# A change to a kernel

A Trainium2 kernel in raw Bass. Each change is traced through the code before it is run; then its result is given, and at the end why.

## The inputs

From the reference program:

~~~python
kernel_name = 'mk_xattn_ffn_d1_seqx_r2_e5b600'
~~~

The reference program's inputs, by name, type and shape:

~~~text
x: float32 [16, 224, 512]
ctx_768: float32 [16, 750, 384]
mask_BxS2_bk0: bool [16, 750]
L0_xattn_W_q: float32 [512, 512]
L0_xattn_W_k: float32 [384, 512]
L0_xattn_W_v: float32 [384, 512]
L0_xattn_W_o: float32 [512, 512]
L0_xattn_b_o: float32 [512]
L0_ffn_Wr: float32 [512, 8]
L0_ffn_W1: float32 [8, 512, 2048]
L0_ffn_W2: float32 [8, 2048, 512]
~~~

## The kernel

This version passes the check below. Parts that the changes do not touch are left out, as marked.

~~~python
from contextlib import ExitStack
import concourse.bass as bass
from concourse import mybir
F32 = mybir.dt.float32
F32R = mybir.dt.float32r
I32 = mybir.dt.int32
U32 = mybir.dt.uint32
U8 = mybir.dt.uint8
ALU = mybir.AluOpType
ACT = mybir.ActivationFunctionType
AX = mybir.AxisListType
B, S, D = 16, 224, 512
SK, DC = 750, 384
H, DH = 8, 64
E, F = 8, 2048
NTOK = B * S
CAP = 1120
R = 112
NT = NTOK // R
KC = 125
NKEY = 2 * KC
DCH, CCH = D // 128, DC // 128
HP = H // 2
# ... lines 24 to 26 left out
NPAIR = B // 2
TP = 4
# ... lines 29 to 34 left out
def f32(ap):
    return ap.bitcast(F32)
# ... lines 37 to 39 left out
def held(engine, passed, sem, value):
    engine.wait_ge(sem, value)
    engine.sem_inc(passed, 1)
def preamble(nc, T, A):
    with ExitStack() as ctx:
# ... lines 45 to 47 left out
        sem = lambda n: ctx.enter_context(nc.semaphore(n))
# ... lines 49 to 52 left out
        def _(sp):
            sp.dma_start(mrow[:], A["mask"]).then_inc(mask_in, 16)
            load_front(sp, T, A, 0)
            sp.dma_start(T["bias"][:], A["bo"].rearrange("(a n) -> a n", a=1).partition_broadcast(R)).then_inc(b_in, 16)
# ... lines 57 to 59 left out
        def _(pool):
            pool.memset(T["ident"][:], 0.0).then_inc(cleared, 1)
# ... lines 62 to 68 left out
        def _(dve):
# ... lines 70 to 82 left out
        def _(pe):
# ... lines 84 to 86 left out
def load_front(sp, T, A, p):
    x = A["x"].rearrange("(q t r) d -> q r t d", t=TP, r=R)[bass.ds(p, 1)]
    sp.dma_start(T["x_sb"][:], x.rearrange("o r t d -> (o r) t d")).then_inc(T["x_in"], 16)
    for b in range(2):
        c = A["ctx"].rearrange("(q b) (c r) d -> q b r c d", b=2, r=KC)[bass.ds(p, 1)]
        sp.dma_start(T["c_sb"][:, 2 * b:2 * b + 2, :],
                     c[:, b, :, SK // KC - 2:SK // KC, :].rearrange("o r c d -> (o r) c d")).then_inc(T["c_in"], 16)
def clear_dump_rows(sp, T, A):
# ... lines 95 to 139 stand in the diff
    return out
def attention_short(nc, T, A):
    with ExitStack() as ctx:
        def sb(name, shape, dt=F32):
            return ctx.enter_context(nc.sbuf_tensor(name, shape, dt))
        def psum(name):
            return ctx.enter_context(nc.psum_tensor(name, [128, 512], F32))
        def sem(name):
            return ctx.enter_context(nc.semaphore(name))
        x_sb, c_sb, x_in, c_in = T["x_sb"], T["c_sb"], T["x_in"], T["c_in"]
        m_sb, mb = sb("m_sb", [R, 2, NKEY], U8), sb("mask_bias", [R, 2, NKEY])
        xr = sb("x_res", [R, TP, D])
        xn2 = sb("xn2", [R, TP, D])
# ... lines 153 to 157 left out
        P = sb("probs", [R, 4, 2, NKEY])
        pT = [sb(f"pT_{k}", [KC, 2, 2 * S], F32R) for k in ("hi", "lo")]
        oT = [sb(f"oT_{k}", [128, HP, TP * R], F32R) for k in ("hi", "lo")]
# ... lines 161 to 163 left out
        ring_slots = [w_raw[:, 0, :], w_raw[:, 1, :]] + [idle[:, i * D:(i + 1) * D] for i in range(DCH * TP * R // D)]
        NS = len(ring_slots)
        lgT = sb("lgT", [E, TP * R])
        nmax, ssum, rsum = sb("nmax", [R, 4, 2]), sb("ssum", [R, 4, 2]), sb("rsum", [R, 4, 2])
        st1, mv1, rs1 = sb("st1", [R, TP, 6]), sb("mv1", [R, TP, 2]), sb("rs1", [R, TP])
        st2, mv2, rs2 = sb("st2", [R, TP, 6]), sb("mv2", [R, TP, 2]), sb("rs2", [R, TP])
        psS, psT = [psum("psS0"), psum("psS1")], [psum("psT0"), psum("psT1")]
        psO, psJ = [psum("psO0"), psum("psO1")], [psum("psJ0"), psum("psJ1")]
        m_in, xr_in = sem("m_in"), sem("xr_in")
        x2_out, xn2_out = sem("x2_out"), sem("xn2_out")
        proj_mm, proj_hi, proj_done = sem("proj_mm"), sem("proj_hi"), sem("proj_done")
        s_mm, masked, exped, recip, normed = sem("s_mm"), sem("masked"), sem("exped"), sem("recip"), sem("normed")
        t_mm, pt_hi, pt_lo = sem("t_mm"), sem("pt_hi"), sem("pt_lo")
        o_mm, o_hi, o_lo = sem("o_mm"), sem("o_hi"), sem("o_lo")
        st1_done, var1, eps1, rs1_done, xn_done = sem("st1_done"), sem("var1"), sem("eps1"), sem("rs1_done"), sem("xn_done")
        st2_done, var2, eps2, rs2_done, xn2_done = sem("st2_done"), sem("var2"), sem("eps2"), sem("rs2_done"), sem("xn2_done")
        biased, lg_copied, lg_t, mbias, zeros = sem("biased"), sem("lg_copied"), sem("lg_t"), sem("mbias"), sem("zeros")
        passed = sem("passed")
        w_in, w_hi, w_lo = [sem(f"w_in{i}") for i in range(NS)], sem("w_hi_done"), sem("w_lo_done")
        rows = lambda ap, p, t=TP: ap.rearrange("(q t r) d -> q r t d", t=t, r=R)[bass.ds(p, 1)].rearrange("o r t d -> (o r) t d")
# ... lines 184 to 234 stand in the diff
                pool.wait_ge(var_sem, n)
                nc.gpsimd.tensor_tensor(rs, mv, T["eps"][0:R, 0:cols], ALU.add).then_inc(e_sem, 1)
                pool.wait_ge(e_sem, n)
# ... lines 238 to 270 stand in the diff
                    nc.scalar.activation(cT[0][:, i, :], src[:, 0:TP * KC], ACT.Copy).then_inc(proj_hi, 1)
                elif kind == "v":
                    nc.scalar.activation(v_sb[0][:, i, :, 0:64], v_half(src, 0), ACT.Copy)
                    nc.scalar.activation(v_sb[0][:, i, :, 128:192], v_half(src, 1), ACT.Copy).then_inc(proj_hi, 1)
                elif kind == "q":
                    nc.scalar.activation(qz[0][0][0:64, i % 2, :], src[0:64, 0:TP * R], ACT.Copy)
# ... lines 277 to 286 stand in the diff
                            e = nc.scalar.activation(P[:, i % 4, it, :], P[:, i % 4, it, :], ACT.Exp,
                                                     bias=nmax[:, i % 4, it:it + 1], scale=-1.0,
                                                     accum_out=ssum[:, i % 4, it:it + 1])
                        e.then_inc(exped, 1)
                    elif kind == "t":
# ... lines 292 to 321 stand in the diff
                    a, h, o = src[:, 0:TP * KC], cT[0][:, i, :], cT[1][:, i, :]
                elif kind == "v":
                    nc.vector.tensor_tensor(v_sb[1][:, i, :, 0:64], v_half(src, 0), f32(v_sb[0][:, i, :, 0:64]), ALU.subtract)
                    a, h, o = v_half(src, 1), v_sb[0][:, i, :, 128:192], v_sb[1][:, i, :, 128:192]
                elif kind == "q":
                    nc.vector.tensor_tensor(qz[0][1][0:64, i % 2, :], src[0:64, 0:TP * R], f32(qz[0][0][0:64, i % 2, :]), ALU.subtract)
                    a, h, o = src[64:128, 0:TP * R], qz[1][0][64:128, i % 2, :], qz[1][1][64:128, i % 2, :]
                else:
                    a, h, o = src[:, 0:TP * KC], kT[0][:, i % 2, :], kT[1][:, i % 2, :]
                nc.vector.tensor_tensor(o, a, f32(h), ALU.subtract).then_inc(proj_done, 1)
            def front_stats(n, t):
                if t == 0:
                    dve.wait_ge(x_in, 16 * n)
                s = nc.vector.bn_stats(st1[:, t, :], x_sb[:, t, :])
                if t == TP - 1:
                    s.then_inc(st1_done, 1)
            def front_aggr(n):
                held(dve, passed, st1_done, n)
                for t in range(TP):
                    s = nc.vector.bn_aggr(mv1[:, t, :], st1[:, t, :])
                s.then_inc(var1, 1)
            def front_apply(n, t):
                if t == 0:
                    dve.wait_ge(rs1_done, n)
                s = nc.vector.tensor_scalar(x_sb[:, t, :], x_sb[:, t, :], mv1[:, t, 0:1], rs1[:, t:t + 1],
                                            ALU.subtract, ALU.mult)
                if t == TP - 1:
                    s.then_inc(xn_done, 1)
            def mask_bias(n):
# ... lines 351 to 377 stand in the diff
                        for it in range(2):
                            s = nc.vector.tensor_tensor_reduce(
# ... lines 380 to 418 stand in the diff
            for t in range(TP):
                front_apply(1, t)
# ... lines 421 to 441 stand in the diff
            def product(out, stationary, moving, n, first=True, last=True):
                for c in range(n):
                    for j, (a, b) in enumerate(((0, 0), (0, 1), (1, 0))):
                        mm = nc.tensor.matmul(out, stationary(a, c), moving(b, c), start=first and c == 0 and j == 0,
                                              stop=last and c == n - 1 and j == 2, skip_group_check=True)
                return mm
            def w(name):
# ... lines 449 to 465 stand in the diff
                        mm = nc.tensor.transpose(out[:, t * R:(t + 1) * R], x_sb[:, t, i * 128:(i + 1) * 128], ident[0:R, 0:R])
                elif kind == "fc":
                    pe.wait_ge(c_in, 32 * n)
# ... lines 469 to 509 stand in the diff
                            mm = product(psS[i % 2][0:R, it * NKEY:(it + 1) * NKEY],
                                         lambda k, c: qz[h][k][:, hp % 2, at:at + R],
                                         lambda k, c: kT[k][:, hp % 2, b * NKEY:(b + 1) * NKEY], 1)
# ... lines 513 to 519 stand in the diff
                                mm = nc.tensor.transpose(psT[i % 2][0:KC, c * S + it * R:c * S + (it + 1) * R],
                                                         P[:, i % 4, it, c * KC:(c + 1) * KC], ident[0:R, 0:R])
# ... lines 522 to 545 stand in the diff
    for h in range(H):
        out += [("q", h, 0), ("k", h, 0)]
        for it in range(2):
            out += [("s", h, it), ("pT", h, it), ("o", h, it)]
    for it in range(2):
        out += [("oT", 0, it), ("wo", 0, it), ("x2T", 0, it), ("lg", 0, it)]
    return out
def attention_general(nc, T, A):
    with ExitStack() as ctx:
        def sb(name, shape, dt=F32):
            return ctx.enter_context(nc.sbuf_tensor(f"g_{name}", shape, dt))
        def sem(name):
            return ctx.enter_context(nc.semaphore(f"g_{name}"))
        NK, HALF = SK // KC, SK // 2
        ORDER = general_order()
        w = sb("w", [128, WCH, D])
        wq, wk, wv, wo = (w[:, PARTS[name][0]:chunks_before(name), :] for name in ("wq", "wk", "wv", "wo"))
        x_sb, xr, xn2, c_sb = sb("x", [R, 2, D]), sb("xr", [R, 2, D]), sb("xn2", [R, 2, D]), sb("c", [KC, NK, DC])
        m_sb, mb, P = sb("m", [R, SK], U8), sb("mask_bias", [R, SK]), sb("probs", [R, SK])
        xT, cT = sb("xT", [128, DCH, 2 * R]), sb("cT", [128, CCH, SK])
        qT, kT, v_sb = sb("qT", [DH, 2 * R]), sb("kT", [DH, SK]), sb("v", [KC, NK, D])
        pT, o_sb, oT, x2T = sb("pT", [KC, NK, R]), sb("o", [R, 2, D]), sb("oT", [128, DCH, R]), sb("x2T", [128, DCH, R])
        nmin, ssum = sb("nmin", [R, 3]), sb("ssum", [R, 2])
        st, mv, rs = sb("st", [R, 2, 6]), sb("mv", [R, 2, 2]), sb("rs", [R, 2])
        ps = [ctx.enter_context(nc.psum_tensor(f"g_ps{i}", [128, 512], F32)) for i in range(2)]
        w_in, x_in, c_in, m_in, xr_in, out_done, xn2_out = (sem("w_in"), sem("x_in"), sem("c_in"), sem("m_in"), sem("xr_in"),
                                                            sem("out_done"), sem("xn2_out"))
        made, taken, step, masked, exped, normed = sem("made"), sem("taken"), sem("step"), sem("masked"), sem("exped"), sem("normed")
        passed = sem("passed")
        var, eps, rs_done, xn_done, x2_done, xn2_done = (sem("var"), sem("eps"), sem("rs_done"), sem("xn_done"), sem("x2_done"),
                                                         sem("xn2_done"))
# ... lines 577 to 580 left out
        def _(sp):
            sp.wait_ge(T["x_in"], 16)
            sp.wait_ge(T["c_in"], 32)
            for name, (at, n) in PARTS.items():
                sp.dma_start(w[:, at:at + n, :], A[name].rearrange("(c p) n -> p c n", p=128)).then_inc(w_in, 16)
            clear_dump_rows(sp, T, A)
            with sp.Fori(0, B) as b:
                rows = lambda ap: ap.rearrange("(q t r) d -> q r t d", t=2, r=R)[bass.ds(b, 1)].rearrange("o r t d -> (o r) t d")
                sp.wait_ge(taken, 1 + TAKEN * b)
                sp.dma_start(x_sb[:], rows(A["x"])).then_inc(x_in, 16)
                sp.dma_start(xr[:], rows(A["x"])).then_inc(xr_in, 16)
                sp.dma_start(c_sb[:], A["ctx"].rearrange("q (c r) d -> q r c d", r=KC)[bass.ds(b, 1)]
                             .rearrange("o r c d -> (o r) c d")).then_inc(c_in, 16)
                sp.dma_start(m_sb[:], A["mask"][bass.ds(b, 1), :].partition_broadcast(R)).then_inc(m_in, 16)
                sp.wait_ge(x2_done, 2 * b + 2)
                sp.dma_start(rows(A["out"][0:NTOK, :]), xr[:]).then_inc(out_done, 16)
                sp.wait_ge(xn2_done, 2 * b + 2)
                sp.dma_start(rows(A["xn2"]), xn2[:]).then_inc(xn2_out, 16)
# ... lines 599 to 601 left out
        def _(pool):
            def rstd(n, cols, v, r):
                pool.wait_ge(var, n)
                nc.gpsimd.tensor_tensor(r, v, T["eps"][0:R, 0:cols], ALU.add).then_inc(eps, 1)
                pool.wait_ge(eps, n)
                nc.gpsimd.tensor_tensor(r, r, T["mhalf"][0:R, 0:cols], ALU.pow).then_inc(rs_done, 1)
# ... lines 608 to 612 left out
        def _(act):
            with act.Fori(0, B) as b:
                for i in range(2 * H):
                    act.wait_ge(masked, 2 * H * b + i + 1)
                    nc.scalar.activation(P[:], P[:], ACT.Exp, bias=nmin[:, 2:3], scale=-1.0, accum_out=ssum[:, 0:1]).then_inc(exped, 1)
        @block.vector
        def _(dve):
            dve.sem_inc(taken, 1)
            with dve.Fori(0, B) as b:
# ... lines 622 to 634 left out
                for it in range(2):
                    nc.vector.tensor_scalar(x_sb[:, it, :], x_sb[:, it, :], mv[:, it, 0:1], rs[:, it:it + 1],
                                            ALU.subtract, ALU.mult).then_inc(xn_done, 1)
                dve.wait_ge(xr_in, 16 * b + 16)
                for it in range(2):
                    then(nc.vector.tensor_tensor(xr[:, it, :], xr[:, it, :], T["bias"][:], ALU.add))
                for n, (kind, i, it) in enumerate(ORDER):
# ... lines 642 to 645 left out
                    if kind == "xT":
                        last = nc.vector.tensor_copy(xT[:, i, :], ps[0][:, 0:2 * R])
                    elif kind == "cT":
                        nc.vector.tensor_copy(cT[:, i, 0:HALF], ps[0][:, 0:HALF])
                        last = nc.vector.tensor_copy(cT[:, i, HALF:SK], ps[1][:, 0:HALF])
# ... lines 651 to 657 left out
                    elif kind == "s":
# ... lines 659 to 663 left out
                        nc.vector.tensor_tensor(nmin[:, 2:3], nmin[:, 0:1], nmin[:, 1:2], ALU.min).then_inc(masked, 1)
# ... lines 665 to 676 left out
                    elif kind == "wo":
                        nc.vector.tensor_tensor(xr[:, it, :], ps[0][0:R, :], xr[:, it, :], ALU.add).then_inc(x2_done, 1)
# ... lines 679 to 682 left out
                        nc.vector.tensor_scalar(xn2[:, it, :], xr[:, it, :], mv[:, it, 0:1], rs[:, it:it + 1],
                                                ALU.subtract, ALU.mult).then_inc(xn2_done, 1)
# ... lines 685 to 687 left out
                        last = nc.vector.tensor_copy(T["logits"][:, :, bass.ds(2 * b + it, 1)].rearrange("p e o -> p (e o)"),
                                                     ps[0][0:R, 0:E])
                    if kind != "wo":
                        last.then_inc(taken, 1)
                assert done[0] == GSTEPS
        @block.tensor
        def _(pe):
# ... lines 695 to 699 left out
            pe.wait_ge(w_in, 64)
            with pe.Fori(0, B) as b:
                for n, (kind, i, it) in enumerate(ORDER):
                    pe.wait_ge(taken, 1 + TAKEN * b + sum(k != "wo" for k, _, _ in ORDER[:n]))
# ... lines 704 to 775 left out
def router(nc, T, A):
    with ExitStack() as ctx:
        def sb(name, shape, dt=F32):
            return ctx.enter_context(nc.sbuf_tensor(name, shape, dt))
        def sem(name):
            return ctx.enter_context(nc.semaphore(name))
# ... lines 782 to 787 left out
        ps = ctx.enter_context(nc.psum_tensor("count_ps", [128, 512], F32))
# ... lines 789 to 874 left out
        def sb(name, shape, dt=F32):
# ... lines 876 to 880 left out
        ge, above, tie, before = sb("ge", [R, E, NT]), sb("above", [R, E, NT]), sb("tie", [R, E, NT]), sb("before_t", [R, E, NT])
# ... lines 882 to 925 left out
            nc.tensor.matmul(ps[0:R, 0:E * NT], T["after"][:], flat(tie[:]), start=True, stop=False)
# ... lines 927 to 946 left out
        def sb(name, shape, dt=F32):
# ... lines 948 to 958 left out
        before, pos_i = T["before"], T["pos_i"]
# ... lines 960 to 1176 left out
                    mm = nc.tensor.transpose(psX[c % 2][:, at:at + m], xg[0:m, t, c * 128:(c + 1) * 128], T["ident"][0:m, 0:m])
# ... lines 1178 to 1222 left out
            nc.tensor.matmul(psI[0:R, 0:E * NT], T["after"][:], flat(T["keep"][:]), start=True, stop=False)
# ... lines 1224 to 1243 left out
        "ident": sb("ident", [128, 128]), "ones": sb("ones", [128, 1]), "mhalf": sb("mhalf", [128, TP]), "eps": sb("eps", [128, TP]),
# ... lines 1245 to 1264 left out
    T["w_in"] = [ctx.enter_context(nc.semaphore(f"w_in{i}")) for i in range(2)]
# ... lines 1266 to 1269 left out
    A = dict(x=x.rearrange("b s d -> (b s) d"), ctx=ctx, mask=mask.bitcast(U8).rearrange("(b k) -> b k", b=B), wq=wq, wk=wk, wv=wv, wo=wo,
             bo=bo, wr=wr, w1=w1, w2=w2, out=out)
    A["xn2"] = nc.dram_tensor("xn2_rows", [NTOK, D], F32, kind="Internal").ap()
    with ExitStack() as stack:
        T = persistent(nc, stack)
# ... lines 1275 to 1277 left out
            T["w_hi"], T["w_lo"] = sb("w_hi", [128, WCH, D], F32R), sb("w_lo", [128, WCH, D], F32R)
            T["bias"], T["wr"] = sb("bias", [R, D]), sb("wr", [128, DCH, E])
# ... lines 1280 to 1312 left out
~~~

## The check

Each version is built for the chip and then run in the instruction-level simulator with its race detector on. The run must end, and the outputs must be finite and agree with the reference within bounds. A version can fail by a data race, a semaphore race, a deadlock, NaN or inf, wrong values, a read of memory that it has not written, or a refusal by the build. The simulator fills memory that was never written with NaN and refuses most reads of bytes that still belong to an earlier tile. The race detector takes semaphore waits and drains, with what follows from them, as order. Queue order serves between TensorE's matmuls and transposes, except in the row-tile case below; on another engine it does not order a compute instruction's write after an earlier compute instruction's read, whatever the distance. It also counts as data races, when nothing orders them, two engines on one PSUM bank and 32-partition quadrant, reads included; two matmuls from different row tiles of one tiling mode into one bank and quadrant; and two Pool instructions in which different Q7 cores both read or both write the same 16 partitions, the cores being counted from each operand's start partition. A wait on an engine's compute instruction covers its earlier compute instructions. Most reads of SBUF or PSUM bytes last written under another tensor's name are refused, padding included.

## Change 1, to the kernel above

~~~diff
--- before.py
+++ after.py
@@ -95,45 +95,64 @@
     for a in range(CAPT):
         sp.dma_start(A["out"][NTOK + a * 128:NTOK + (a + 1) * 128, :].rearrange("r (a n) -> r a n", n=ZCOLS),
                      T["zrow"][:].unsqueeze(1).to_broadcast([128, D // ZCOLS, ZCOLS])).then_inc(T["dump_cleared"], 16)
-PARTS = {"wv": (0, CCH), "wq": (CCH, DCH), "wk": (CCH + DCH, CCH), "wo": (2 * CCH + DCH, DCH)}
+PARTS = {"wk": (0, CCH), "wq": (CCH, DCH), "wv": (CCH + DCH, CCH), "wo": (2 * CCH + DCH, DCH)}
 WCH = 2 * (CCH + DCH)
 def chunks_before(name):
     return PARTS[name][0] + PARTS[name][1]
-PRO_ORDER = [("fx", 0), ("fx", 1), ("fx", 2), ("fx", 3), ("fc", 0), ("fc", 1), ("fc", 2), ("v", 0), ("v", 1), ("q", 0), ("k", 0)]
-ITER_ORDER = [("v", 2), ("v", 3), ("q", 1), ("k", 1), ("q", 2), ("k", 2), ("q", 3), ("k", 3),
-              ("fx", 0), ("fx", 1), ("fx", 2), ("fx", 3), ("fc", 0), ("fc", 1), ("fc", 2), ("v", 0),
-              ("wo", 0), ("wo", 1), ("wo", 2), ("wo", 3), ("v", 1),
-              ("tt", 0), ("tt", 1), ("q", 0), ("tt", 2), ("tt", 3), ("k", 0), ("lg", 0)]
-SPLIT_AT = {("fc", 0): "wv", ("fc", 2): "wq", ("v", 1): "wk"}
-NPRO, NITER = len(PRO_ORDER), len(ITER_ORDER)
-SPLIT = ("fx", "fc", "v", "q", "k")
-HPRO = NPRO
-HITER = sum(k in SPLIT for k, _ in ITER_ORDER)
-LAST_ORDER = ITER_ORDER[:8] + [x for x in ITER_ORDER if x[0] in ("wo", "tt", "lg")]
 NU = 16
 LT = 3
-FRONT = [("fx", 0), ("fx", 1), ("fx", 2), ("fx", 3), ("fc", 0), ("fc", 1), ("fc", 2)]
-def steps(nxt):
-    out = [("s", 0), ("s", 1), ("v", 2), ("v", 3), ("s", 2)]
-    for u in range(3, NU):
-        if u in (3, 6, 10):
-            hp = {3: 1, 6: 2, 10: 3}[u]
-            out += [("q", hp), ("k", hp)]
-        out.append(("s", u))
-        out.append(("t", u - LT))
-        if u - LT - 1 >= 0:
-            out.append(("o", u - LT - 1))
-        if nxt and u > 10:
-            out.append(FRONT[u - 11])
-    out += [("t", 13), ("o", 12)] + FRONT[5:6] * nxt
-    out += [("t", 14), ("o", 13)] + FRONT[6:7] * nxt
-    out += [("t", 15), ("o", 14), ("o", 15)]
-    out += [("v", 0)] * nxt + [("wo", 0), ("wo", 1), ("wo", 2), ("wo", 3)]
-    out += [("v", 1)] * nxt + [("tt", 0), ("tt", 1)] + [("q", 0)] * nxt + [("tt", 2), ("tt", 3)]
-    out += [("k", 0)] * nxt + [("lg", 0)]
+PLACED = {
+    (0, "o"): [("q", 1)],
+    (1, "o"): [("k", 1), ("fs", 0), ("fs", 1)],
+    (2, "s"): [("v", 0)], (2, "o"): [("v", 1), ("fs", 2), ("fs", 3)],
+    (3, "t"): [("fa", 0)], (3, "o"): [("wo", 0)],
+    (4, "s"): [("wo", 1)], (4, "o"): [("fp", 0), ("v", 2)],
+    (5, "s"): [("v", 3)], (5, "o"): [("wo", 2), ("ap", 0)],
+    (6, "s"): [("fp", 1)], (6, "o"): [("wo", 3), ("ap", 1)],
+    (7, "s"): [("q", 2)], (7, "t"): [("ap", 2)], (7, "o"): [("k", 2)],
+    (8, "s"): [("ap", 3)], (8, "o"): [("q", 3), ("fp", 2)],
+    (9, "o"): [("k", 3), ("fp", 3)],
+    (10, "s"): [("tt", 0)], (10, "t"): [("fx", 0)], (10, "o"): [("tt", 1)],
+    (11, "s"): [("fx", 1)], (11, "t"): [("tt", 2)], (11, "o"): [("fx", 2)],
+    (12, "s"): [("tt", 3)], (12, "t"): [("fx", 3)], (12, "o"): [("fc", 0)],
+    (13, "s"): [("fc", 1)], (13, "t"): [("fc", 2)], (13, "o"): [("lg", 0)],
+    (14, "s"): [("lt", 0), ("q", 0)], (14, "o"): [("k", 0)],
+    (15, "s"): [("mb", 0)],
+}
+OF_PREVIOUS = ("wo", "ap", "tt", "lg", "lt")
+OF_NEXT = [("fx", 0), ("fx", 1), ("fx", 2), ("fx", 3), ("fc", 0), ("fc", 1), ("fc", 2), ("q", 0), ("k", 0),
+           ("fs", 0), ("fs", 1), ("fs", 2), ("fs", 3), ("fa", 0), ("fp", 0), ("fp", 1), ("fp", 2), ("fp", 3), ("mb", 0)]
+LAST_STEPS = [("t", -3), ("o", -4), ("t", -2), ("o", -3), ("wo", 0), ("t", -1), ("o", -2), ("wo", 1), ("o", -1), ("ap", 0),
+              ("wo", 2), ("ap", 1), ("tt", 0), ("wo", 3), ("ap", 2), ("tt", 1), ("ap", 3), ("tt", 2), ("tt", 3), ("lg", 0), ("lt", 0)]
+def steps(prev, nxt):
+    if prev and nxt is None:
+        return LAST_STEPS
+    out = []
+    for u in range(NU):
+        for kind, i in (("s", u), ("t", u - LT), ("o", u - LT - 1)):
+            if prev or i >= 0:
+                out.append((kind, i))
+            out += [x for x in PLACED.get((u, kind), []) if (prev or x[0] not in OF_PREVIOUS) and (nxt or x not in OF_NEXT)]
     return out
-def split_steps(nxt):
-    out = steps(nxt)
+PRO_ORDER = [("fc", 0), ("fc", 1), ("fc", 2), ("fx", 0), ("fx", 1), ("fx", 2), ("fx", 3), ("k", 0), ("q", 0)]
+SPLIT_AT = {("fx", 0): "wk", ("k", 0): "wq"}
+SPLIT_LATER = {("s", 0): ("wv", 0), ("s", 1): ("wv", 1), ("k", 1): ("wv", 2),
+               ("s", 4): ("wo", 0), ("s", 5): ("wo", 1), ("s", 6): ("wo", 2), ("s", 7): ("wo", 3)}
+RINGED = ("q", "k", "v", "fx", "fc", "wo", "tt", "lg")
+SPLIT = ("fx", "fc", "v", "q", "k")
+def ring_order(prev, nxt):
+    return [x for x in steps(prev, nxt) if x[0] in RINGED]
+NPRO, NITER, NFIRST = len(PRO_ORDER), len(ring_order(True, True)), len(ring_order(False, True))
+HITER = sum(k in SPLIT for k, _ in ring_order(True, True))
+assert (NPRO + NFIRST) == NITER and NITER % 2 == 0
+def ring_start(p):
+    if isinstance(p, int) and p == 0:
+        return NPRO
+    if isinstance(p, int) and p == NPAIR:
+        return NITER * (NPAIR - 1) + len(ring_order(True, False))
+    return NITER * p
+def with_order(src_steps):
+    out = list(src_steps)
     for n in range(len(out) - 1):
         if out[n][0] == "s" and out[n + 1][0] == "t":
             out[n], out[n + 1] = out[n + 1], out[n]
@@ -184,51 +203,60 @@
         def m_row(p, b):
             v = A["mask"].rearrange("(q b) k -> q b k", b=2)[bass.ds(p, 1)]
             return v[:, b, SK - NKEY:SK].partition_broadcast(R)
-        def order(nxt):
-            return ITER_ORDER if nxt else LAST_ORDER
-        def ring(p, nxt, kind, i):
-            return PRO_ORDER.index((kind, i)) if p is None else order(nxt).index((kind, i)) + NPRO + NITER * p
-        def bank(p, nxt, kind, i):
-            if kind == "tt":
-                return psT[i % 2]
-            return psJ[(PRO_ORDER.index((kind, i)) if p is None else order(nxt).index((kind, i)) + NPRO) % 2]
-        def hi_count(p, nxt, kind, i):
+        def index(p, prev, nxt, kind, i):
+            return (PRO_ORDER if p is None else ring_order(prev, nxt)).index((kind, i))
+        def ring(p, prev, nxt, kind, i):
+            return index(p, prev, nxt, kind, i) + (0 if p is None else ring_start(p))
+        def bank(p, prev, nxt, kind, i):
+            first = 0 if p is None or not isinstance(p, int) else ring_start(p)
+            return psJ[(first + index(p, prev, nxt, kind, i)) % 2]
+        def hi_count(p, prev, nxt, kind, i):
             if p is None:
                 return PRO_ORDER.index((kind, i)) + 1
-            return [x for x in order(nxt) if x[0] in SPLIT].index((kind, i)) + 1 + HPRO + HITER * p
+            return [x for x in ring_order(prev, nxt) if x[0] in SPLIT].index((kind, i)) + 1 + NPRO + HITER * p
         def v_half(src, h):
             return src[0:KC, 0:D].rearrange("p (a h d) -> p a h d", h=2, d=DH)[:, :, h, :]
+        def chunk_at(name, n):
+            return PARTS[name][0] + n
+        def unit(i):
+            return (i % NU) // 4, (i // 2) % 2, i % 2
         block = ctx.enter_context(nc.Block())
         @block.sync
         def _(sp):
             def load_mask(p):
                 for b in range(2):
                     sp.dma_start(m_sb[:, b, :], m_row(p, b)).then_inc(m_in, 16)
-            def iteration(p, nxt):
+            def load_ahead(p):
+                sp.wait_ge(proj_mm, ring_start(p) - 2)
+                load_front(sp, T, A, p + 1)
+                sp.wait_ge(mbias, p + 1)
+                load_mask(p + 1)
+            def rows_out(p, prev, nxt):
+                sp.wait_ge(proj_done, ring(p, prev, nxt, "wo", TP - 1) + 1)
+                sp.dma_start(rows(A["out"][0:NTOK, :], p - 1), xr[:]).then_inc(x2_out, 16)
+                sp.wait_ge(xn2_done, TP * p)
+                sp.dma_start(rows(A["xn2"], p - 1), xn2[:]).then_inc(xn2_out, 16)
+                sp.wait_ge(x2_out, 16 * p)
+                held(sp, passed, xn2_out, 16 * p)
+            def load_rows(p):
                 sp.dma_start(xr[:], rows(A["x"], p)).then_inc(xr_in, 16)
-                if nxt:
-                    sp.wait_ge(proj_mm, PRO_ORDER.index(("fc", CCH - 1)) + 1 if isinstance(p, int) and p == 0 else ring(p - 1, True, "fc", 2) + 1)
-                    load_front(sp, T, A, p + 1)
-                    sp.wait_ge(mbias, p + 1)
-                    load_mask(p + 1)
-                    if isinstance(p, int) and p == 0:
-                        clear_dump_rows(sp, T, A)
-                sp.wait_ge(proj_done, ring(p, nxt, "wo", TP - 1) + 1)
-                sp.dma_start(rows(A["out"][0:NTOK, :], p), xr[:]).then_inc(x2_out, 16)
-                sp.wait_ge(xn2_done, TP * p + TP)
-                sp.dma_start(rows(A["xn2"], p), xn2[:]).then_inc(xn2_out, 16)
-                sp.wait_ge(x2_out, 16 * p + 16)
-                held(sp, passed, xn2_out, 16 * p + 16)
             load_mask(0)
             for name, (at, n) in PARTS.items():
                 for c in range(at, at + n):
                     if c >= NS:
                         sp.wait_ge(w_lo, c - NS + 1)
                     sp.dma_start(ring_slots[c % NS], A[name][(c - at) * 128:(c - at + 1) * 128, :]).then_inc(w_in[c % NS], 16)
-            iteration(0, True)
+                if name == "wq":
+                    load_ahead(0)
+                    load_rows(0)
+            clear_dump_rows(sp, T, A)
             with sp.Fori(1, NPAIR - 1) as p:
-                iteration(p, True)
-            iteration(NPAIR - 1, False)
+                load_ahead(p)
+                rows_out(p, True, True)
+                load_rows(p)
+            rows_out(NPAIR - 1, True, False)
+            load_rows(NPAIR - 1)
+            rows_out(NPAIR, True, None)
         @block.gpsimd
         def _(pool):
             def rstd(n, var_sem, mv, rs, e_sem, out_sem, cols):
@@ -238,33 +266,39 @@
                 nc.gpsimd.tensor_tensor(rs, rs, T["mhalf"][0:R, 0:cols], ALU.pow).then_inc(out_sem, 1)
             def front_ln(n):
                 rstd(n, var1, mv1[:, :, 1], rs1[:, :], eps1, rs1_done, TP)
-            def iteration(p, nxt):
-                pool.wait_ge(xr_in, 16 * p + 16)
-                for t in range(TP):
-                    nc.gpsimd.tensor_tensor(xr[:, t, :], xr[:, t, :], T["bias"][:], ALU.add).then_inc(biased, 1)
+            def tail_ln(p, t):
+                rstd(TP * p - TP + t + 1, var2, mv2[:, t, 1:2], rs2[:, t:t + 1], eps2, rs2_done, 1)
+            def iteration(p, prev, nxt):
                 for u in range(NU):
                     pool.wait_ge(exped, NU * p + u + 1)
                     nc.gpsimd.tensor_tensor(rsum[:, u % 4, :], ssum[:, u % 4, :], T["minus_one"][0:R, :], ALU.pow).then_inc(recip, 1)
                     pool.wait_ge(recip, NU * p + u + 1)
                     nc.gpsimd.tensor_tensor(P[:, u % 4], P[:, u % 4], rsum[:, u % 4, :].unsqueeze(2).to_broadcast([R, 2, NKEY]),
                                             ALU.mult).then_inc(normed, 1)
-                    if nxt and u == TP:
+                    if nxt and u == 3:
                         front_ln(p + 2)
-                for t in range(TP):
-                    rstd(TP * p + t + 1, var2, mv2[:, t, 1:2], rs2[:, t:t + 1], eps2, rs2_done, 1)
+                    if prev and u in (4, 5, 6, 7):
+                        tail_ln(p, u - 4)
+                    if u in (11, 12, 13, 14):
+                        t = u - 11
+                        if t == 0:
+                            pool.wait_ge(xr_in, 16 * p + 16)
+                        nc.gpsimd.tensor_tensor(xr[:, t, :], xr[:, t, :], T["bias"][:], ALU.add).then_inc(biased, 1)
             front_ln(1)
             for h in range(2):
                 for k in range(2):
                     nc.gpsimd.memset(f32(qz[h][k][:]), 0.0).then_inc(zeros, 1)
-            iteration(0, True)
+            iteration(0, False, True)
             with pool.Fori(1, NPAIR - 1) as p:
-                iteration(p, True)
-            iteration(NPAIR - 1, False)
+                iteration(p, True, True)
+            iteration(NPAIR - 1, True, False)
+            for t in range(TP):
+                tail_ln(NPAIR, t)
         @block.scalar
         def _(act):
-            def split_hi(p, nxt, kind, i):
-                act.wait_ge(proj_mm, ring(p, nxt, kind, i) + 1)
-                src = bank(p, nxt, kind, i)
+            def split_hi(p, prev, nxt, kind, i):
+                act.wait_ge(proj_mm, ring(p, prev, nxt, kind, i) + 1)
+                src = bank(p, prev, nxt, kind, i)
                 if kind == "fx":
                     nc.scalar.activation(xT[0][:, i, :], src[:, 0:TP * R], ACT.Copy).then_inc(proj_hi, 1)
                 elif kind == "fc":
@@ -277,10 +311,14 @@
                     nc.scalar.activation(qz[1][0][64:128, i % 2, :], src[64:128, 0:TP * R], ACT.Copy).then_inc(proj_hi, 1)
                 else:
                     nc.scalar.activation(kT[0][:, i % 2, :], src[:, 0:TP * KC], ACT.Copy).then_inc(proj_hi, 1)
-            def iteration(p, nxt):
-                for kind, i in split_steps(nxt):
+            def split_weight(name, n):
+                c = chunk_at(name, n)
+                act.wait_ge(w_in[c % NS], 16 * (c // NS + 1))
+                nc.scalar.activation(T["w_hi"][:, c, :], ring_slots[c % NS], ACT.Copy).then_inc(w_hi, 1)
+            def iteration(p, prev, nxt):
+                for kind, i in with_order(steps(prev, nxt)):
                     if kind in SPLIT:
-                        split_hi(p, nxt, kind, i)
+                        split_hi(p, prev, nxt, kind, i)
                     elif kind == "s":
                         act.wait_ge(masked, NU * p + i + 1)
                         for it in range(2):
@@ -292,30 +330,28 @@
                         act.wait_ge(t_mm, NU * p + i + 1)
                         nc.scalar.activation(pT[0][:, i % 2, :], psT[i % 2][0:KC, 0:2 * S], ACT.Copy).then_inc(pt_hi, 1)
                     elif kind == "o" and i % 2:
-                        j, hp, b = i // 2, i // 4, (i // 2) % 2
-                        act.wait_ge(o_mm, NU // 2 * p + j + 1)
-                        nc.scalar.activation(oT[0][:, hp, b * S:(b + 1) * S], psO[j % 2][:, 0:S], ACT.Copy).then_inc(o_hi, 1)
-            def split_weight(name):
-                at, n = PARTS[name]
-                for c in range(at, at + n):
-                    act.wait_ge(w_in[c % NS], 16 * (c // NS + 1))
-                    nc.scalar.activation(T["w_hi"][:, c, :], ring_slots[c % NS], ACT.Copy).then_inc(w_hi, 1)
+                        hp, b, _ = unit(i)
+                        act.wait_ge(o_mm, NU // 2 * p + i // 2 + 1)
+                        nc.scalar.activation(oT[0][:, hp, b * S:(b + 1) * S], psO[i // 2 % 2][:, 0:S], ACT.Copy).then_inc(o_hi, 1)
+                    if not prev and (kind, i) in SPLIT_LATER:
+                        split_weight(*SPLIT_LATER[kind, i])
             for kind, i in PRO_ORDER:
                 if (kind, i) in SPLIT_AT:
-                    split_weight(SPLIT_AT[kind, i])
-                if kind == "v" and i == 0:
+                    for n in range(PARTS[SPLIT_AT[kind, i]][1]):
+                        split_weight(SPLIT_AT[kind, i], n)
+                if kind == "q":
                     act.wait_ge(zeros, 6)
-                split_hi(None, True, kind, i)
-            split_weight("wo")
-            iteration(0, True)
+                split_hi(None, False, True, kind, i)
+            iteration(0, False, True)
             with act.Fori(1, NPAIR - 1) as p:
-                iteration(p, True)
-            iteration(NPAIR - 1, False)
+                iteration(p, True, True)
+            iteration(NPAIR - 1, True, False)
+            iteration(NPAIR, True, None)
         @block.vector
         def _(dve):
-            def split_lo(p, nxt, kind, i):
-                dve.wait_ge(proj_hi, hi_count(p, nxt, kind, i))
-                src = bank(p, nxt, kind, i)
+            def split_lo(p, prev, nxt, kind, i):
+                dve.wait_ge(proj_hi, hi_count(p, prev, nxt, kind, i))
+                src = bank(p, prev, nxt, kind, i)
                 if kind == "fx":
                     a, h, o = src[:, 0:TP * R], xT[0][:, i, :], xT[1][:, i, :]
                 elif kind == "fc":
@@ -351,27 +387,29 @@
                 dve.wait_ge(m_in, 32 * n)
                 nc.vector.tensor_scalar(mb[:], m_sb[:], 1.0, BIG, ALU.subtract, ALU.mult).then_inc(mbias, 1)
                 dve.wait_ge(mbias, n)
-            def tail_stats(p, nxt, t):
-                dve.wait_ge(proj_mm, ring(p, nxt, "wo", t) + 1)
+            def tail_stats(p, prev, nxt, t):
+                at = ring(p, prev, nxt, "wo", t) + 1
+                dve.wait_ge(proj_mm, at)
                 if t == 0:
-                    dve.wait_ge(biased, TP * p + TP)
-                nc.vector.tensor_tensor(xr[:, t, :], bank(p, nxt, "wo", t)[0:R, :], xr[:, t, :], ALU.add).then_inc(proj_done, 1)
-                dve.wait_ge(proj_done, ring(p, nxt, "wo", t) + 1)
+                    dve.wait_ge(biased, TP * p)
+                nc.vector.tensor_tensor(xr[:, t, :], bank(p, prev, nxt, "wo", t)[0:R, :], xr[:, t, :], ALU.add).then_inc(proj_done, 1)
+                dve.wait_ge(proj_done, at)
                 nc.vector.bn_stats(st2[:, t, :], xr[:, t, :]).then_inc(st2_done, 1)
-                held(dve, passed, st2_done, TP * p + t + 1)
+                held(dve, passed, st2_done, TP * p - TP + t + 1)
                 nc.vector.bn_aggr(mv2[:, t, :], st2[:, t, :]).then_inc(var2, 1)
             def tail_apply(p, t):
-                dve.wait_ge(rs2_done, TP * p + t + 1)
+                dve.wait_ge(rs2_done, TP * p - TP + t + 1)
                 nc.vector.tensor_scalar(xn2[:, t, :], xr[:, t, :], mv2[:, t, 0:1], rs2[:, t:t + 1],
                                         ALU.subtract, ALU.mult).then_inc(xn2_done, 1)
-            def iteration(p, nxt):
-                for kind, i in steps(nxt):
+            def split_weight(name, n):
+                c = chunk_at(name, n)
+                dve.wait_ge(w_hi, c + 1)
+                nc.vector.tensor_tensor(T["w_lo"][:, c, :], ring_slots[c % NS], f32(T["w_hi"][:, c, :]),
+                                        ALU.subtract).then_inc(w_lo, 1)
+            def iteration(p, prev, nxt):
+                for kind, i in steps(prev, nxt):
                     if kind in SPLIT:
-                        split_lo(p, nxt, kind, i)
-                        if nxt and (kind, i) == ("v", 1):
-                            tail_apply(p, TP - 1)
-                        if nxt and (kind, i) == ("k", 0):
-                            mask_bias(p + 2)
+                        split_lo(p, prev, nxt, kind, i)
                     elif kind == "s":
                         held(dve, passed, s_mm, NU * p + i + 1)
                         b = (i // 2) % 2
@@ -380,39 +418,43 @@
                                 out=P[:, i % 4, it, :], in0=psS[i % 2][0:R, it * NKEY:(it + 1) * NKEY], in1=mb[:, b, :],
                                 scale=SCALE, scalar=BIG, op0=ALU.add, op1=ALU.min, accum_out=nmax[:, i % 4, it:it + 1])
                         s.then_inc(masked, 1)
-                        if nxt and 1 <= i <= TP:
-                            front_stats(p + 2, i - 1)
-                        if nxt and i == TP + 1:
-                            front_aggr(p + 2)
-                        if nxt and TP + 3 <= i <= 2 * TP + 2:
-                            front_apply(p + 2, i - TP - 3)
                     elif kind == "t":
                         dve.wait_ge(pt_hi, NU * p + i + 1)
                         nc.vector.tensor_tensor(pT[1][:, i % 2, :], psT[i % 2][0:KC, 0:2 * S], f32(pT[0][:, i % 2, :]),
                                                 ALU.subtract).then_inc(pt_lo, 1)
                     elif kind == "o" and i % 2:
-                        j, hp, b = i // 2, i // 4, (i // 2) % 2
-                        dve.wait_ge(o_hi, NU // 2 * p + j + 1)
-                        nc.vector.tensor_tensor(oT[1][:, hp, b * S:(b + 1) * S], psO[j % 2][:, 0:S],
+                        hp, b, _ = unit(i)
+                        dve.wait_ge(o_hi, NU // 2 * p + i // 2 + 1)
+                        nc.vector.tensor_tensor(oT[1][:, hp, b * S:(b + 1) * S], psO[i // 2 % 2][:, 0:S],
                                                 f32(oT[0][:, hp, b * S:(b + 1) * S]), ALU.subtract).then_inc(o_lo, 1)
+                    elif kind == "fs":
+                        front_stats(p + 2, i)
+                    elif kind == "fa":
+                        front_aggr(p + 2)
+                    elif kind == "fp":
+                        front_apply(p + 2, i)
+                    elif kind == "mb":
+                        mask_bias(p + 2)
                     elif kind == "wo":
-                        tail_stats(p, nxt, i)
-                        if i:
-                            tail_apply(p, i - 1)
-                        if i == TP - 1 and not nxt:
-                            tail_apply(p, i)
+                        tail_stats(p, prev, nxt, i)
+                    elif kind == "ap":
+                        tail_apply(p, i)
                     elif kind == "tt":
-                        dve.wait_ge(proj_mm, ring(p, nxt, "tt", i) + 1)
-                        src = bank(p, nxt, "tt", i)[:, 0:DCH * R].rearrange("p (c r) -> p c r", c=DCH)
+                        dve.wait_ge(proj_mm, ring(p, prev, nxt, "tt", i) + 1)
+                        src = bank(p, prev, nxt, "tt", i)[:, 0:DCH * R].rearrange("p (c r) -> p c r", c=DCH)
                         nc.vector.tensor_copy(x2T[:, :, i * R:(i + 1) * R], src).then_inc(proj_done, 1)
                     elif kind == "lg":
-                        dve.wait_ge(proj_mm, ring(p, nxt, "lg", 0) + 1)
-                        src = bank(p, nxt, "lg", 0)
+                        dve.wait_ge(proj_mm, ring(p, prev, nxt, "lg", 0) + 1)
+                        src = bank(p, prev, nxt, "lg", 0)
                         nc.vector.tensor_copy(lgT[:], src[0:E, 0:TP * R]).then_inc(lg_copied, 1)
-                        dve.wait_ge(lg_t, p + 1)
+                    elif kind == "lt":
+                        dve.wait_ge(lg_t, p)
+                        src = bank(p, prev, nxt, "lg", 0)
                         nc.vector.tensor_copy(
-                            T["logits"][:, :, bass.ds(p * TP, TP)].rearrange("p e t -> p t e"),
+                            T["logits"][:, :, bass.ds(p * TP - TP, TP)].rearrange("p e t -> p t e"),
                             src[0:R, TP * R:TP * R + TP * E].rearrange("p (t e) -> p t e", e=E)).then_inc(proj_done, 1)
+                    if not prev and (kind, i) in SPLIT_LATER:
+                        split_weight(*SPLIT_LATER[kind, i])
             for t in range(TP):
                 front_stats(1, t)
             front_aggr(1)
@@ -421,21 +463,16 @@
             for k in range(2):
                 nc.vector.memset(f32(v_sb[k][:, :, :, 64:128]), 0.0).then_inc(zeros, 1)
             mask_bias(1)
-            def split_weight(name):
-                at, n = PARTS[name]
-                for c in range(at, at + n):
-                    dve.wait_ge(w_hi, c + 1)
-                    nc.vector.tensor_tensor(T["w_lo"][:, c, :], ring_slots[c % NS], f32(T["w_hi"][:, c, :]),
-                                            ALU.subtract).then_inc(w_lo, 1)
             for kind, i in PRO_ORDER:
                 if (kind, i) in SPLIT_AT:
-                    split_weight(SPLIT_AT[kind, i])
-                split_lo(None, True, kind, i)
-            split_weight("wo")
-            iteration(0, True)
+                    for n in range(PARTS[SPLIT_AT[kind, i]][1]):
+                        split_weight(SPLIT_AT[kind, i], n)
+                split_lo(None, False, True, kind, i)
+            iteration(0, False, True)
             with dve.Fori(1, NPAIR - 1) as p:
-                iteration(p, True)
-            iteration(NPAIR - 1, False)
+                iteration(p, True, True)
+            iteration(NPAIR - 1, True, False)
+            iteration(NPAIR, True, None)
         @block.tensor
         def _(pe):
             ident = T["ident"]
@@ -449,17 +486,15 @@
                 at, n = PARTS[name]
                 return [T["w_hi"][:, at:at + n, :], T["w_lo"][:, at:at + n, :]]
             wq, wk, wv, wo = w("wq"), w("wk"), w("wv"), w("wo")
-            def proj(p, nxt, kind, i, n):
-                at = ring(p, nxt, kind, i)
-                out = bank(p, nxt, kind, i)
-                if (p is not None or at >= 2) and (kind, i) not in (("tt", 0), ("tt", 1)):
-                    last = {("q", 0): ("wo", TP - 1), ("k", 0): ("v", 1), ("tt", 2): ("tt", 0),
-                            ("tt", 3): ("tt", 1)}.get((kind, i)) if p is not None else None
-                    pe.wait_ge(proj_done, ring(p, nxt, *last) + 1 if last else at - 1)
-                if p is None and (kind, i) in (("v", 0), ("q", 0), ("k", 0)):
+            def proj(p, prev, nxt, kind, i, n):
+                at = ring(p, prev, nxt, kind, i)
+                out = bank(p, prev, nxt, kind, i)
+                if p is not None or at >= 2:
+                    pe.wait_ge(proj_done, at - 1)
+                if p is None and kind in ("q", "k"):
                     pe.wait_ge(w_lo, chunks_before("w" + kind))
-                if isinstance(p, int) and p == 0 and (kind, i) == ("wo", 0):
-                    pe.wait_ge(w_lo, WCH)
+                if kind == "v" and not prev:
+                    pe.wait_ge(w_lo, chunks_before("wv"))
                 if kind == "fx":
                     pe.wait_ge(xn_done, n)
                     for t in range(TP):
@@ -469,41 +504,40 @@
                     for j in range(TP):
                         mm = nc.tensor.transpose(out[:, j * KC:(j + 1) * KC], c_sb[:, j, i * 128:(i + 1) * 128], ident[0:KC, 0:KC])
                 elif kind == "v":
-                    if i == 0:
-                        pe.wait_ge(proj_done, ring(p, nxt, "fc", CCH - 1) + 1)
                     mm = product(out[0:KC, :], lambda k, c: cT[k][:, c, i * KC:(i + 1) * KC], lambda k, c: wv[k][:, c, :], CCH)
                 elif kind == "q":
+                    if i == 0:
+                        pe.wait_ge(proj_done, ring(p, prev, nxt, "fx", DCH - 1) + 1)
                     mm = product(out[:, 0:TP * R], lambda k, c: wq[k][:, c, i * 128:(i + 1) * 128], lambda k, c: xT[k][:, c, :], DCH)
                 elif kind == "k":
+                    if i == 0:
+                        pe.wait_ge(proj_done, ring(p, prev, nxt, "fc", CCH - 1) + 1)
                     mm = product(out[:, 0:TP * KC], lambda k, c: wk[k][:, c, i * 128:(i + 1) * 128], lambda k, c: cT[k][:, c, :], CCH)
                 elif kind == "wo":
                     if i == 0:
-                        pe.wait_ge(o_lo, NU // 2 * p + NU // 2)
+                        pe.wait_ge(w_lo, WCH)
+                    if i % 2 == 0:
+                        pe.wait_ge(o_lo, NU // 2 * p - 1 + i // 2)
                     mm = product(out[0:R, :], lambda k, c: oT[k][:, c, i * R:(i + 1) * R], lambda k, c: wo[k][:, c, :], HP)
                 elif kind == "tt":
-                    pe.wait_ge(xn2_done, TP * p + i + 1)
+                    pe.wait_ge(xn2_done, TP * p - TP + i + 1)
                     for c in range(DCH):
                         mm = nc.tensor.transpose(out[:, c * R:(c + 1) * R], xn2[:, i, c * 128:(c + 1) * 128], ident[0:R, 0:R])
                 else:
-                    pe.wait_ge(proj_done, ring(p, nxt, "tt", TP - 1) + 1)
+                    pe.wait_ge(proj_done, ring(p, prev, nxt, "tt", TP - 1) + 1)
                     for c in range(DCH):
                         mm = nc.tensor.matmul(out[0:E, 0:TP * R], T["wr"][:, c, :], x2T[:, c, :], start=c == 0, stop=c == DCH - 1)
                 mm.then_inc(proj_mm, 1)
-                if kind == "lg":
-                    held(pe, passed, lg_copied, p + 1)
-                    for t in range(TP):
-                        mm = nc.tensor.transpose(out[0:R, TP * R + t * E:TP * R + (t + 1) * E], lgT[:, t * R:(t + 1) * R], ident[0:E, 0:E])
-                    mm.then_inc(lg_t, 1)
-            def iteration(p, nxt):
-                for kind, i in steps(nxt):
-                    hp, b, h = i // 4, (i // 2) % 2, i % 2
+            def iteration(p, prev, nxt):
+                for kind, i in steps(prev, nxt):
+                    hp, b, h = unit(i)
+                    early = not prev and i < 2
                     if kind == "s":
                         if i == 0:
-                            first = isinstance(p, int) and p == 0
-                            pe.wait_ge(proj_done, (ring(None, True, "k", 0) if first else ring(p - 1, True, "k", 0)) + 1)
+                            pe.wait_ge(proj_done, ring_start(p))
                         elif i % 4 == 0:
-                            pe.wait_ge(proj_done, ring(p, nxt, "k", hp) + 1)
-                        if i >= 2:
+                            pe.wait_ge(proj_done, ring(p, prev, nxt, "k", hp) + 1)
+                        if not early:
                             pe.wait_ge(masked, NU * p + i - 1)
                         for it in range(2):
                             at = b * S + it * R
@@ -513,7 +547,7 @@
                         mm.then_inc(s_mm, 1)
                     elif kind == "t":
                         pe.wait_ge(normed, NU * p + i + 1)
-                        if i >= 2:
+                        if not early:
                             pe.wait_ge(pt_lo, NU * p + i - 1)
                         for c in range(2):
                             for it in range(2):
@@ -522,24 +556,31 @@
                         mm.then_inc(t_mm, 1)
                     elif kind == "o":
                         pe.wait_ge(pt_lo, NU * p + i + 1)
-                        if i == 2:
-                            pe.wait_ge(proj_done, ring(p, nxt, "v", 3) + 1)
-                        if i % 2 == 0 and i >= 4:
+                        if i in (0, 2):
+                            pe.wait_ge(proj_done, ring(p, prev, nxt, "v", i + 1) + 1)
+                        if i % 2 == 0 and (prev or i >= 4):
                             pe.wait_ge(o_lo, NU // 2 * p + i // 2 - 1)
                         mm = product(psO[(i // 2) % 2][:, 0:S], lambda k, c: v_sb[k][:, 2 * b + c, hp, h * DH:h * DH + 128],
                                      lambda k, c: pT[k][:, i % 2, c * S:(c + 1) * S], 2, first=h == 0, last=h == 1)
                         if h:
                             mm.then_inc(o_mm, 1)
-                    else:
-                        proj(p, nxt, kind, i, p + 2)
+                    elif kind in RINGED:
+                        proj(p, prev, nxt, kind, i, p + 2)
+                    elif kind == "lt":
+                        out = bank(p, prev, nxt, "lg", 0)
+                        held(pe, passed, lg_copied, p)
+                        for t in range(TP):
+                            mm = nc.tensor.transpose(out[0:R, TP * R + t * E:TP * R + (t + 1) * E], lgT[:, t * R:(t + 1) * R], ident[0:E, 0:E])
+                        mm.then_inc(lg_t, 1)
             for kind, i in PRO_ORDER:
-                if kind == "v" and i == 0:
+                if kind == "q":
                     pe.wait_ge(zeros, 6)
-                proj(None, True, kind, i, 1)
-            iteration(0, True)
+                proj(None, False, True, kind, i, 1)
+            iteration(0, False, True)
             with pe.Fori(1, NPAIR - 1) as p:
-                iteration(p, True)
-            iteration(NPAIR - 1, False)
+                iteration(p, True, True)
+            iteration(NPAIR - 1, True, False)
+            iteration(NPAIR, True, None)
 GSTEPS = 5 + 2 * H + 2
 def general_order():
     out = [("xT", c, 0) for c in range(DCH)] + [("cT", c, 0) for c in range(CCH)] + [("v", j, 0) for j in range(SK // KC)]
~~~

### Trace

1. Hunks in order.
   - PARTS swaps wk and wv.
   - PLACED, steps(prev, nxt) and ring_order carry pair p-1's tail (wo, ap, tt, lg, lt) and pair p+1's front inside pair p.
   - ring, bank and hi_count take prev. "tt" moves from psT to psJ.
   - SP: load_ahead, rows_out, load_rows.
   - Pool: tail_ln and the bias add move into the u loop.
   - ACT and DVE: weight splits are interleaved through SPLIT_LATER, and "lt" is separated from "lg".
   - PE: proj waits become `proj_done, at - 1`.

2. Ring counts.
   - PLACED ringed items: q1,k1,v0,v1,wo0,wo1,v2,v3,wo2,wo3,q2,k2,q3,k3,tt0,fx0,tt1,fx1,tt2,fx2,tt3,fx3,fc0,fc1,fc2,lg,q0,k0. That is 28, so NITER=28.
   - First: 28 minus wo4, tt4, lg = 19, and NPRO=9. 9+19=28, so the assert holds.
   - ring_start(0)=9, ring_start(1)=28, ring_start(7)=196.
   - The (True, False) order drops fx4, fc3, q0, k0: 19 remain. ring_start(8)=196+19=215.
   - Parity: inside Fori `first` is 0 and 28p is even. For p=0 first=9, p=7 gives 196 and p=8 gives 215. Consistent.

3. Does hi_count stay right for p=0? HITER is the SPLIT kinds: 28-9=19. For p=0 the base is 9 and the items number 19, reaching 28. For p=1, 9+19+idx starts at 29. For p=7, 9+133=142; ACT has done 9+7·19=142. It matches.

4. Are proj_done increments in ring order? DVE walks steps(): split_lo, wo, and tt increment in place, while lg's increment comes at "lt".
   - Order near the end: lg at (13,"o"), then s14, then lt, q0.
   - q0 has index 26, so at-1 = 25 relative, meaning items 0..24 are done, which frees the bank of index 24 (fc2). lg is index 25.
   - k0, index 27, waits for 26 items, lg's lt included, and both lg and k0 use the odd bank. PE issues lt before q0, so this is feasible.
   - For p=7: tt3, lg, lt, with nothing ringed after. For p=8: lg then lt. Fine.

5. Prologue: fc0-2, fx0-3, k0, q0 take ring 0-8.
   - At p=0 the first item is q1 (ring 9), bank psJ[1], waiting 8. Ring 7 is k0, also psJ[1]. Good.
   - proj k with i=0 waits ring(fc2)+1=3, and q0 waits ring(fx3)+1=7.
   - SPLIT_AT splits wk before fx0 and wq before k0. PE's k waits w_lo 3 and q waits chunks_before("wq")=7. ACT order is wk, fx, wq, k. No circle: PE issues k0 after fx3, and ACT splits wq before k0 without needing PE.
   - `zeros` wait 6: ACT waits before q, the only prologue writer of qz; PE before q. DVE's two v_sb memsets and Pool's four make six, DVE's two ahead of the prologue splits on its queue.

6. Do the v zero columns order against ACT's v writes? These go to other columns, 0:64 and 128:192, after the zeros wait.

7. Weight ring on SP, where NS=2+DCH*TP*R//D = 2+4·448//512 = 2+3 = 5. `idle` stands in lines left out; it presumably aliases a buffer unused early, and its size is 4·448=1792 floats per partition.
   - The old version split wo before iteration(0) ended its prologue. Now splits continue to ("s",7) of pair 0. The question is what `idle` names: candidates of [128, DCH, TP*R] shape are x2T and xT.
   - xT is needed in the prologue by fx, while weights were split there, so x2T fits: with prev False, nothing writes x2T in pair 0 (tt begins in pair 1). Lines 161 to 163 are left out, so the alias is not proved.
   - If x2T, its first write at pair 1 is by DVE after DVE's own ring reads. Those reads (w_lo) must be waited. DVE's tt waits proj_mm for tt, whose PE instruction follows wo0, which waited `w_lo, WCH`. That orders it.
   - The "refuse a read under another name" rule: lg reads x2T after fresh writes under the x2T view.

8. SP sequence: load_mask(0), then wk (0-2), wq (3-6) with c>=5 waiting w_lo c-4.
   - After wq: load_ahead(0) waits proj_mm 9-2=7, then load_front(1) into x_sb and c_sb.
   - proj_mm 7 = fc0-2 and fx0-3 all complete, so x_sb and c_sb are free. It needs xT splits, which ACT does after wk. No wait on wq's later chunks.
   - Then mbias 1, load_mask(1), and load_rows(0) into xr.
   - Then wv chunks 7-9 (waiting w_lo 3,4,5), and wo 10-13 (w_lo 6..9). Splits of wv2 happen at k1, and wo0..3 at s4..s7. Chunk 13 waits w_lo 9: wv1 at s1 gives chunk 8 done = 9. Fine.

9. Circles in pair 0. Each engine runs its list.
   - ACT at s0: masked, exp, then split wv0, needing w_in chunk 7. SP needs w_lo 3 and proj_mm 7: met.
   - v0 placed at (2,"s"); PE waits `w_lo, chunks_before("wv")`=10, i.e. chunk 9 split at k1, placed at (1,"o").
   - For prev False, (0,"o") with i=-4 is not appended, yet its PLACED items are: `if prev or i >= 0` guards only the append. So q1, s1, k1, fs0, fs1, s2, v0. w_lo 10 precedes v0 on DVE and ACT.
   - with_order swaps s followed at once by t on ACT; per-engine counts unaffected.

10. s/t/o under prev: i = u - LT goes negative, -3..-1, for the previous pair.
    - Counts NU*p+i+1 fit. Is i%4 for P, i%2 for banks continuous? NU=16, so yes. unit(-4): (12)//4=3, (-2)%2=0, 0. Good.
    - i=-4 "o": `i % 2 == 0 and (prev ...)`: o_lo 8p-2-1 = 8p-3. j=8p-2 (its psO bank last held 8p-4, whose count is 8p-3). Correct.
    - masked wait for s0, `not early`: 16p-1 means s(-2) masked, psS bank 0 free. For `t` -3: pt_lo 16p-4 covers unit -5, same psT parity. Right.
    - P slot u%4: s at u writes slot u%4, previously held by u-4, read by t(u-4). DVE's masked write at s_u needs t_mm(u-4) seen. Step order puts t(u-4) at row u-1, where DVE waits pt_hi(u-4), which follows t_mm. Ordered. At p=0 the same.
    - ssum: ACT at u writes slot u%4; Pool read by recip(u-4), normed follows, PE t waits normed, ACT waits t_mm. Ordered.

11. kT and qz hold two slots, hp%2. q0 for the next pair is written at row 14, slot 0, previously hp=2, used by s8..s11.
    - ACT's writing q0 waits proj_mm of q0, a PE instruction after s14. PE completes in order and a wait covers earlier ones.
    - q2 at row 7 (slot 0) after s7. hp=0 was s0-3. q3 at (8,"o"), after s8; hp 1 is s4-7. k3 at (9,"o"). q1 at (0,"o"): prior hp=3, s12-15 of the previous pair, done. s4 waits k1 in proj_done; q1 earlier. Good.

12. v_sb: read by o(-4..-1), the last at row 3 (u=3 gives i=-1).
    - Slots: batch b uses chunks 2b, 2b+1. v0 is written at (2,"s") and v1 at (2,"o"), slots of b=0. Previous units reading b=0 with hp=3 are 12,13 = i -4,-3, done in rows 0 and 1. Units 14,15 (b=1) finish by row 3; v2 is placed at (4,"o") and v3 at (5,"s"). Good.
    - o0 at row 4 waits v1; o2 at row 6 waits v3. Good. v0 at row 2 follows o(-3) on PE, so ACT's wait on proj_mm orders it.
    - cT: v0-3 and k1-3 read cT[p]. fc0 for the next pair is written at row 12, after k3. xT: fx0 next at row 10 after q3 at row 8. ordered by proj_mm.

13. oT: wo reads all hp. New pair writes oT at o1 (row 5, "o" i=1), columns 0:224, hp 0.
    - wo0 (rows 0:112) at row 3, wo1 at (4,"s"), wo2 at (5,"o"), wo3 at (6,"o"). wo0, wo1 cover columns 0:224, b=0; wo2, wo3 cover 224:448, b=1.
    - o1's ACT copy at row 5 waits o_mm, whose PE matmul follows wo1. Good. o3, at row 7, writes b=1 hp0, after wo3 on PE. Good.
    - wo0 waits o_lo 8p-1: unit 13, b=0 hp=3 is j=8p-2, count 8p-1. wo2 waits 8p: j=8p-1, count 8p. Right. wo2 o_lo at row 3 "o" -1: fine.
    - The DVE write to oT[1] follows o_hi. Good.

14. xr: the bias add for pair p at Pool u=11-14 needs load_rows(p), which follows rows_out(p) on SP.
    - rows_out(p) waits xn2_done 4p, the ap3 at (8,"s"), and x2_out 16p. Pool at u=11 waits xr_in 16(p+1). PE and DVE progress to row 8 needs Pool u up to about 5-8: tail_ln(3) at u=7. ap3 needs rs2_done 4p. Pool u=7 needs exped 8, no circle.
    - load_ahead(p) precedes rows_out on SP, waiting proj_mm ring_start(p)-2: for p≥1 that is all up to lg, index 25, covering fc2; and mbias p+1, done by "mb" in pair p-1. So it is early. Then fs0 at row 1 waits x_in.
    - load_rows overwrites xr after ap reads: xn2_done waited. Pool's earlier xr access is covered through biased→DVE→xn2_done.
    - tail_stats waits biased TP*p. Good.

15. xn2: ap0 in pair p writes xn2 while rows_out(p-1)'s DMA may read. DVE needs xn2_out 16(p-1): DVE has `biased` 4p, Pool's, after xr_in, which SP issued after `held(... xn2_out)`. Ordered. PE's tt reads of the previous pair: DVE read proj_done after tt's proj_mm. Good.

16. Pool tail_ln(t) at u=4..7 waits var2, from DVE wo_t: wo0 row 3, wo1 (4,"s"), wo2 (5,"o"), wo3 (6,"o").
    - At u=6 Pool, after normalising unit 6, waits wo2's var2. DVE at wo2 (row 5) needs PE wo2, after s5, t2, o1: all need normed of unit 2. Fine.
    - At u=7 it waits wo3 on row 6, needing normed up to 3. front_ln at u=3 needs fa at (3,"t"), which needs t0, normed of unit 0, and the x load. No circle.
    - ap0 at (5,"o") needs rs2 from Pool u=4, ap1 row 6 from u=5 (exped 6: s5 masked). ap2 (7,"t") needs Pool u=6: exped of s6, ACT's s6 precedes. ap3 at (8,"s") needs u=7, exped(7). ACT before s7's exp: on row 6 it has o2, nothing needing ap. Fine. But PE order: fx, tt wait xn2 much later, row 10.
    - The final: LAST_STEPS has ap0 after o-1, with the final tail_ln after Pool's iteration(7). wo0 comes after o-3, wo1 after o-2, but wo0 waits o_lo 8p-1: o-3 in list before it, DVE done. wo2 after o-1. Good.

17. mv2/st2/rs2 reuse across pairs: DVE writes st2 and mv2 after Pool's earlier reads, ordered by rs2_done waits; Pool writes rs2 after DVE's read, ordered by var2 chain. x_sb: load_front(p+1) versus fp writes: proj_mm covers PE readers of xT, after xn_done. mb: mask_bias at row 15 after s15's own DVE reads; `held(... s_mm)` does not cover the DVE reads.
    - Question: is mb's overwrite ordered after s15's reads on DVE? On engines other than TensorE queue order does not order a compute instruction's write after an earlier compute instruction's read. The wait `dve.wait_ge(m_in, 32 * n)` gives nothing about s15.
    - In the printed row 15 order: s15, mb at once. The old placement was after k0 with many waits (t15, o15) behind s15. Now the DVE wrote masked for s14, s15, and s15's reader is directly followed by mask_bias with only the m_in wait, satisfied long ago. The masked increment of s15 reaches DVE only after mb.
    - So `tensor_tensor_reduce(... in1=mb[:, b, :])`, b=1 for units 14, 15, still reading mb while `tensor_scalar(mb[:], m_sb[:], ...)` writes it has no order. For s14, lt and q0 waits may cover it; s15 has none.

18. Does something between close it? For s15 two instructions per it, then mask_bias's m_in wait on load_mask(p+1), issued at pair p's start. No wait covers s15. It stands in pair 0 already: u=15 "s", then ("mb", 0) kept since nxt is True.

19. Weighing. Numbers, counters and banks hold; dependencies close without a cycle, apart from the unseen `idle`. The one open hazard is DVE's mb write after s15's mb read, certain in program order on the first pair. The forecast is a data race in SBUF on mask_bias.

Verdict before the run: it fails with a data race (chance of passing: 14 in 100).

### Result

The version failed with a data race.

~~~text
RaceCondition: Single-core race (core 0)
WRITE(mask_bias) without proper synchronization with prior op READ(mask_bias) which is DVE instruction #165, but this WRITE is only synchronized with DVE instructions through #158.
Prior Instruction I-1346 : DVE TENSOR_TENSOR_REDUCE_ADD_MIN out=[dt.float32@probs_set+1750:[[2000, 112], [1, 250]], dt.float32@nmax_set+7:[[8, 112], [1, 1]]] in=[dt.float32@psS1_set+250:[[512, 112], [1, 250]], dt.float32@mask_bias_set+250:[[500, 112], [1, 250]], 340282346638528860000000000000000000000, -0.125] isa_opcode=174 verify=True op_name=TENSOR_TENSOR_REDUCE_ADD_MIN rd1_en=True subdim=0 shape=CustomDveShape.TTSS imm2=0.0 row=1 perf_max=0 stateful=False 
Current Instruction I-1348 : DVE TensorScalarPtr wait:S[m_in]>=64 out=[dt.float32@mask_bias_set:[[500, 112], [1, 500]]] in=[dt.uint8@m_sb_set:[[500, 112], [1, 500]], 1, 340282346638528860000000000000000000000] op0=AluOpType.subtract reverse0=False op1=AluOpType.mult reverse1=False apply_transpose=False is_tensor_scalar_addr=False is_scalar_tensor_tensor=False is_tensor_tensor_scan=False negate_second_output=False  update:S[mbias]++1
~~~

## Trying a fix

Step 17 found it: the write into `mask_bias` (I-1348) waits only on `m_in` >= 64, while unit 15's read (I-1346, DVE #165) lies beyond #158. The write needs unit 15's `masked` count; placing that wait under "mb" spares the prologue's call.

~~~diff
--- before.py
+++ after.py
@@ -435,4 +435,5 @@
                         front_apply(p + 2, i)
                     elif kind == "mb":
+                        dve.wait_ge(masked, NU * p + NU)
                         mask_bias(p + 2)
                     elif kind == "wo":
~~~

Unit 15's second reduction raises `masked` to NU * p + NU, and waiting for that count covers every earlier read of `mb`. The increment precedes the wait on the same engine, so no circle arises, and only the vector engine raises `masked`. No other printed buffer shows the same slip. What remains is a fault in pairs 1 to 7 that the stop in pair 0 hid, such as the unseen `idle` alias. Chance of passing: 83 in 100.

The patched version passed the check.

The patched version passes, which confirms the wait and shows no second fault in pairs 1 to 7 in the simulator; it was not run on a chip. The patch cures the fault and keeps the whole schedule. It gives up only the start of the refill, and of DVE's later work, before the reduction completes. The same wait inside `mask_bias`, counted from `n`, is another place; it was not run.

## Why change 1 failed

The check's rule decides the case: off TensorE, queue order does not order a compute instruction's write after an earlier compute instruction's read. Before the change `mask_bias` followed `split_lo` of `("k", 0)`, behind unit 15's `pt_hi` wait, which lies downstream of its `masked`. Harm on a chip is unclear: the Trainium skill's Vector engine page measures same-engine reads after writes as unsafe, but that is not this order of accesses.

The trace in hindsight. The forecast of a data race on `mask_bias` was right, by the true cause. Step 17 decided it.

False steps:
- Step 14, "for p≥1 that is all up to lg, index 25": at p=1 the threshold is 26, and pair 0 has no lg, so the 26th item is fc2.
- Step 16, "all need normed of unit 2": only t2 does; s5 waits on `masked`, o1 on unit 1's `pt_lo`.
- Step 16, "on row 6 it has o2": ACT acts only on odd "o".
- Step 16, "fx, tt wait xn2": only tt waits on `xn2_done`; fx waits on `xn_done`.
- Step 17, "proj_mm covers PE readers of xT": `load_front` refills `x_sb`, whose PE readers are the fx transposes, and those the count covers; `xT` is read by q, and q0 lies past `ring_start(p) - 2`.
- Step 18, "two instructions per it": one per it, two in all.

Step 7 guessed `idle` from left-out lines, and its list of candidates omits the printed `oT`, which has that shape too, `HP` and `DCH` both being 4. The patched version, which leaves those lines alone, passes the check. That settles the deadlock doubts for the simulator and shows the ring slots sound there, though not which buffer `idle` names.

To carry over. When a reschedule changes what stands between a buffer's last reader and its refill on one queue other than TensorE's, check that some wait or drain between them covers that reader's completion, whatever the distance. Here the wait on the refill's input DMA did not, since that DMA does not follow the read.
